# Splitting the per-channel-group max/min statistics of the residual stream into smaller VectorE steps across the attention pipeline

A Trainium2 kernel in raw Bass, reviewed for correctness before it was run.

## The reference

~~~python
import numpy as np
import jax
import jax.numpy as jnp
def _softmax(x, axis=-1):
    return jax.nn.softmax(x, axis=axis)
def _gelu(x):
    return jax.nn.gelu(x, approximate=True)
def _silu(x):
    return jax.nn.silu(x)
def _sigmoid(x):
    return jax.nn.sigmoid(x)
def _layernorm(x, axis=-1, eps=1e-05):
    m = jnp.mean(x, axis=axis, keepdims=True)
    v = jnp.var(x, axis=axis, keepdims=True)
    return (x - m) / jnp.sqrt(v + eps)
def _scatter_add(tgt, idx, src, axis=0):
    return tgt.at[idx].add(src)
def _segment_sum(src, seg, n):
    return jax.ops.segment_sum(src, seg, n)
kernel_name = 'mk_flamingo_gated_d1_seqx_r2_4460f4'
def setup_inputs(seed: int=0):
    np.random.seed(seed)
    _w = jnp.asarray
    def _rec_inputs():
        import jax
        import jax.numpy as jnp
        _rk = jax.random.key(seed)
        x = -0.0002928 + 1 * jax.random.normal(jax.random.fold_in(_rk, 1), (4, 1024, 512), jnp.float32)
        _lenS = 1024 - jax.random.randint(jax.random.fold_in(_rk, 7), (4,), 0, max(1, 1024 // 4) + 1, jnp.int32)
        _lenS2 = 1024 - jax.random.randint(jax.random.fold_in(_rk, 8), (4,), 0, max(1, 1024 // 4) + 1, jnp.int32)
        _ctx_1024P = jax.random.normal(jax.random.fold_in(_rk, 11), (4, 16, 512), jnp.float32)
        _ctx_1024c = jax.random.dirichlet(jax.random.fold_in(_rk, 511), 0.3 * jnp.ones((16,), jnp.float32), (4, 1024))
        _ctx_1024t = jnp.einsum('bsk,bkd->bsd', _ctx_1024c, _ctx_1024P)
        _ctx_1024t = _ctx_1024t * jax.lax.rsqrt(jnp.mean(jnp.square(_ctx_1024t)) + 1e-12) * 0.953939
        ctx_1024 = -1.39393e-06 + 0.999914 * (_ctx_1024t + 0.3 * jax.random.normal(jax.random.fold_in(_rk, 611), (4, 1024, 512), jnp.float32))
        _g = jax.random.normal(jax.random.fold_in(_rk, 9001), (2, 1), jnp.float32)
        _g = jnp.sign(_g) * jnp.maximum(jnp.abs(_g), 1.0) + (_g == 0) * 1.0
        g_xattn = _g[0]
        g_ffn = _g[1]
        return (x, ctx_1024, g_xattn, g_ffn)
    x, ctx_1024, g_xattn, g_ffn = _rec_inputs()
    def _L0_xattn_setup():
        import jax, jax.numpy as jnp
        import numpy as np
        ROPE_BASE = 10000.0
        def rotate_half(x):
            d = x.shape[-1] // 2
            return jnp.concatenate([-x[..., d:], x[..., :d]], axis=-1)
        def rope_cos_sin(seq_len, head_dim, dtype=jnp.float32):
            inv_freq = 1.0 / ROPE_BASE ** (jnp.arange(0, head_dim, 2, dtype=jnp.float32) / head_dim)
            t = jnp.arange(seq_len, dtype=jnp.float32)
            freqs = jnp.outer(t, inv_freq)
            emb = jnp.concatenate([freqs, freqs], axis=-1)
            return (jnp.cos(emb).astype(dtype), jnp.sin(emb).astype(dtype))
        def alibi_slopes(num_heads):
            return jnp.asarray([2.0 ** (-8.0 * i / num_heads) for i in range(1, num_heads + 1)], dtype=jnp.float32)
        key = jax.random.key(seed)
        k1, k2, k3 = jax.random.split(key, 3)
        B, T, H = (2, 1024, 512)
        return {'q': jax.random.normal(k1, (B, T, H), dtype=jnp.float32), 'k': jax.random.normal(k2, (B, T, H), dtype=jnp.float32), 'v': jax.random.normal(k3, (B, T, H), dtype=jnp.float32), 'num_heads': 16}
    _L0_xattn_all = _L0_xattn_setup()
    _L0_xattn_in = {k: v for k, v in _L0_xattn_all.items() if k in ()}
    del _L0_xattn_all
    def _L0_ffn_setup():
        import jax, jax.numpy as jnp
        import numpy as np
        BLOCK = 32
        W_BITS = 4
        ACT_BITS = 16
        def act_qdq(x):
            qmax = 2.0 ** (ACT_BITS - 1) - 1.0
            scale = jnp.maximum(jnp.max(jnp.abs(x)) / qmax, 1e-12)
            return jnp.clip(jnp.round(x / scale), -qmax - 1.0, qmax) * scale
        def fixed_qdq_u16(x):
            scale = 1.0 / 65536.0
            return jnp.clip(jnp.round(x / scale), 0.0, 65535.0) * scale
        def lpbq_dequant(w):
            O, I = w.shape
            qmax = 2.0 ** (W_BITS - 1) - 1.0
            wb = w.reshape(O, I // BLOCK, BLOCK)
            s = jnp.maximum(jnp.max(jnp.abs(wb), axis=-1, keepdims=True) / qmax, 1e-12)
            wq = jnp.clip(jnp.round(wb / s), -qmax - 1.0, qmax) * s
            return wq.reshape(O, I)
        key = jax.random.key(seed)
        k1, k2, k3, k4 = jax.random.split(key, 4)
        B, S, H, I = (2, 2048, 512, 1536)
        x = jax.random.normal(k1, (B, S, H), jnp.float32)
        w_gate = jax.random.normal(k2, (I, H), jnp.float32) * 0.02
        w_up = jax.random.normal(k3, (I, H), jnp.float32) * 0.02
        w_down = jax.random.normal(k4, (H, I), jnp.float32) * 0.02
        return {'x': x, 'w_gate': w_gate, 'w_up': w_up, 'w_down': w_down}
    _L0_ffn_all = _L0_ffn_setup()
    _L0_ffn_in = {k: v for k, v in _L0_ffn_all.items() if k in ('w_gate', 'w_up', 'w_down')}
    del _L0_ffn_all
    return {'x': x, 'ctx_1024': ctx_1024, 'g_xattn': g_xattn, 'g_ffn': g_ffn, 'L0_ffn_w_gate': _L0_ffn_in['w_gate'], 'L0_ffn_w_up': _L0_ffn_in['w_up'], 'L0_ffn_w_down': _L0_ffn_in['w_down']}
def reference(x, ctx_1024, g_xattn, g_ffn, L0_ffn_w_gate, L0_ffn_w_up, L0_ffn_w_down):
    import jax
    import jax.numpy as jnp
    def _L0_xattn_ref(q, k, v, num_heads):
        import jax, jax.numpy as jnp
        import numpy as np
        ROPE_BASE = 10000.0
        def rotate_half(x):
            d = x.shape[-1] // 2
            return jnp.concatenate([-x[..., d:], x[..., :d]], axis=-1)
        def rope_cos_sin(seq_len, head_dim, dtype=jnp.float32):
            inv_freq = 1.0 / ROPE_BASE ** (jnp.arange(0, head_dim, 2, dtype=jnp.float32) / head_dim)
            t = jnp.arange(seq_len, dtype=jnp.float32)
            freqs = jnp.outer(t, inv_freq)
            emb = jnp.concatenate([freqs, freqs], axis=-1)
            return (jnp.cos(emb).astype(dtype), jnp.sin(emb).astype(dtype))
        def alibi_slopes(num_heads):
            return jnp.asarray([2.0 ** (-8.0 * i / num_heads) for i in range(1, num_heads + 1)], dtype=jnp.float32)
        B, T, H = q.shape
        nh = num_heads
        hd = H // nh
        q = q.reshape(B, T, nh, hd)
        k = k.reshape(B, T, nh, hd)
        v = v.reshape(B, T, nh, hd)
        cos, sin = rope_cos_sin(T, hd, q.dtype)
        cos = cos[None, :, None, :]
        sin = sin[None, :, None, :]
        q = q * cos + rotate_half(q) * sin
        k = k * cos + rotate_half(k) * sin
        rel = jnp.arange(T)[None, :] - jnp.arange(T)[:, None]
        bias = alibi_slopes(nh)[:, None, None] * rel.astype(q.dtype)
        scale = 1.0 / jnp.sqrt(jnp.asarray(hd, dtype=q.dtype))
        scores = jnp.einsum('bqhd,bkhd->bhqk', q, k) * scale + bias[None]
        attn = jax.nn.softmax(scores, axis=-1)
        out = jnp.einsum('bhqk,bkhd->bqhd', attn, v)
        return out.reshape(B, T, H)
    def _L0_ffn_ref(x, w_gate, w_up, w_down):
        import jax, jax.numpy as jnp
        import numpy as np
        BLOCK = 32
        W_BITS = 4
        ACT_BITS = 16
        def act_qdq(x):
            qmax = 2.0 ** (ACT_BITS - 1) - 1.0
            scale = jnp.maximum(jnp.max(jnp.abs(x)) / qmax, 1e-12)
            return jnp.clip(jnp.round(x / scale), -qmax - 1.0, qmax) * scale
        def fixed_qdq_u16(x):
            scale = 1.0 / 65536.0
            return jnp.clip(jnp.round(x / scale), 0.0, 65535.0) * scale
        def lpbq_dequant(w):
            O, I = w.shape
            qmax = 2.0 ** (W_BITS - 1) - 1.0
            wb = w.reshape(O, I // BLOCK, BLOCK)
            s = jnp.maximum(jnp.max(jnp.abs(wb), axis=-1, keepdims=True) / qmax, 1e-12)
            wq = jnp.clip(jnp.round(wb / s), -qmax - 1.0, qmax) * s
            return wq.reshape(O, I)
        x = act_qdq(x)
        up = act_qdq(x @ lpbq_dequant(w_up).T)
        gate = act_qdq(x @ lpbq_dequant(w_gate).T)
        sig = fixed_qdq_u16(jax.nn.sigmoid(gate))
        gate = act_qdq(gate * sig)
        o = act_qdq(gate * up)
        return o @ lpbq_dequant(w_down).T
    x = x + jnp.tanh(g_xattn[0]) * _L0_xattn_ref(_layernorm(x, axis=-1), ctx_1024, ctx_1024, 16)
    x = x + jnp.tanh(g_ffn[0]) * _L0_ffn_ref(_layernorm(x, axis=-1), L0_ffn_w_gate, L0_ffn_w_up, L0_ffn_w_down)
    return x
_drawn_inputs = setup_inputs
def setup_inputs(seed=0):
    import zlib
    import numpy as np
    out = dict(_drawn_inputs(seed))
    spreads = {}
    factors = {}
    for name, (base, spread) in spreads.items():
        noise = np.random.default_rng([zlib.crc32(name.encode()), seed]).standard_normal(out[name].shape)
        drawn = base * np.exp(spread * noise) if base else spread * noise
        out[name] = jnp.asarray(drawn.astype(out[name].dtype))
    for name, factor in factors.items():
        out[name] = (out[name] * factor).astype(out[name].dtype)
    return out
~~~

## The kernel before

This version passed the check below.

Parts that the change does not touch are left out, as marked.

~~~python
from contextlib import ExitStack
import concourse.bass as bass
import numpy as np
from concourse import mybir
ALU = mybir.AluOpType
ACT = mybir.ActivationFunctionType
AX = mybir.AxisListType
F32 = mybir.dt.float32
F32R = mybir.dt.float32r
F16 = mybir.dt.float16
I16 = mybir.dt.int16
U16 = mybir.dt.uint16
RMAX = bass.bass_isa.ReduceOp.max
B, T, H, NH, HD, I = 4, 1024, 512, 16, 32, 1536
N = B * T
NT = N // 128
OT = I // 128
CC = H // 128
NCH = N // 512
MAGIC = 12582912.0
QMAX = 32767.0
SCALE = float(np.float32(1.0) / np.sqrt(np.float32(HD)))
NQ = B * NH // 4
NHALF = 2 * NQ
LEAD = 3
class Program:
# ... lines 27 to 31 left out
    def sem(self, name):
        if name not in self.sems:
            self.sems[name] = self.ctx.enter_context(self.nc.semaphore(name))
# ... lines 35 to 80 left out
    def maxabs(self, o, i, *w):
        return self.op("dve", lambda e: e.tensor_reduce(o, i, AX.X, ALU.max, apply_absolute_value=True), w)
    def rowmax(self, o, i, *w):
        return self.op("dve", lambda e: e.tensor_reduce(o, i, AX.X, ALU.max), w)
    def rowmin(self, o, i, *w):
        return self.op("dve", lambda e: e.tensor_reduce(o, i, AX.X, ALU.min), w)
    def product_max(self, o, a, b, acc, *w):
# ... lines 88 to 104 left out
def flamingo_block_kernel(nc, x, ctx_in, gx, gf, wg, wu, wd, cos_d, sin_d, id_d, bias_d, out):
    with ExitStack() as ctx:
        P = Program(nc, ctx)
        A = Arena(nc)
# ... lines 109 to 130 left out
def build(nc, ctx, P, A, x, ctx_in, gx, gf, wg, wu, wd, cos_d, sin_d, id_d, bias_d, out):
    x2_d = nc.dram_tensor("x2_scratch", (N, H), F32).ap()
    gate_d = nc.dram_tensor("gate_scratch", (OT, 128, N), F32).ap()
    up_d = nc.dram_tensor("up_scratch", (OT, 128, N), F32).ap()
    wt_d = [[nc.dram_tensor(f"wt{m}{j}_scratch", (128, OT, H), F16).ap() for j in range(2)] for m in range(3)]
# ... lines 136 to 140 left out
    quad = [ctx.enter_context(nc.psum_tensor(f"quad{i}", [128, 1024], F32)) for i in range(4)]
# ... lines 142 to 166 left out
    NXL, NWL, NWQ, NP = 4, 3, 2, 4
# ... lines 168 to 173 left out
    QA = [A(f"QA{i}", [128, 2 * T], F32R) for i in range(4)]
    KA = [A(f"KA{i}", [128, 2 * T], F32R) for i in range(4)]
# ... lines 176 to 184 left out
    st2 = A("st2", [128, 8, 4, 6], F32)
    rmx = A("rmx", [128, 8, 4], F32)
    rmn = A("rmn", [128, 8, 4], F32)
    ya = [A(f"ya{i}", [128, 8], F32) for i in range(4)]
    wsc = A("wsc", [128, 12 * 16], F32)
# ... lines 190 to 210 left out
    def rstd(mv, rs, a, last):
        s = slice(8 * a, 8 * a + 8)
        t = P.ts("dve", nwt[0][:, :], mv[:, s, 1], 1e-5, None, ALU.add, None, last, rstd_done[0])
        t0 = P.tt("pool", nwt[1][:, :], nwt[0][:, :], half[:, :], ALU.pow, t, t_half)
# ... lines 215 to 226 left out
    def ln1_steps(first, last):
        a, z = 8 * first, 8 * last
        for n in range(a, z + 3):
# ... lines 230 to 232 left out
            if n >= a + 3:
# ... lines 234 to 237 left out
                if m % 8 == 7:
                    t = yield from rstd(mv1, rs1, m // 8, st_free[m % 2])
                    c = slice(m - 7, m + 1)
                    t_rs1[m // 8] = P.stt(nm1[:, c], mv1[:, c, 0], -1.0, rs1[:, c], ALU.mult, ALU.mult, t)
            yield
# ... lines 243 to 252 left out
    def weight_steps(m):
# ... lines 254 to 270 left out
        def rest(n, h, s, ps, th):
            tl = P.tt("dve", wh[h][1][:, :], ps[:, 0:512], wh[h][0][:, :], ALU.subtract, th, wh_free[h][1])
            slot_free[s] = tl
            for i, tw in ((0, th), (1, tl)):
                if m < 2:
                    dst, src = wt_d[m][i][:, n, :], wh[h][i][:, :]
                else:
                    ct, pc = n // 3, n % 3
                    dst = wt_d[m][i][:, 4 * pc:4 * pc + 4, 128 * ct:128 * ct + 128]
# ... lines 280 to 291 left out
        t_rc = P.recip(wrc[:, :], wsc[:, :], t, sc_free[0])
        t_mx = P.rowmax(wmx[:, 4 * m:4 * m + 1], wsc[:, :], t)
        yield
        t_mx = P.op("pool", lambda e: e.partition_all_reduce(wmx[:, 4 * m + 1:4 * m + 2], wmx[:, 4 * m:4 * m + 1], 128, RMAX), [t_mx])
# ... lines 296 to 300 left out
        t = P.recip(wmx[:, 4 * m + 3:4 * m + 4], wmx[:, 4 * m + 2:4 * m + 3], t)
        t_sc = P.ts("dve", wsc[:, :], wsc[:, :], wmx[:, 4 * m + 3:4 * m + 4], None, ALU.mult, None, t)
        for k in range(14):
            if k + 2 < 12:
                load(k + 2)
            late = []
            if k >= 2:
                n = k - 2
                c, h = n % NWQ, n % 2
                s, ps = slot()
                for a in range(4):
                    tp = P.tr(ps[:, 128 * a:128 * a + 128], wq[c][:, 128 * a:128 * a + 128], ident[:, :],
                              scaled[n], slot_free[s], t_id, sig=a == 3)
                wq_free[c] = tp
                th = P.act(wh[h][0][:, :], ps[:, 0:512], ACT.Copy, tp, wh_free[h][0])
                late.append(lambda: rest(n, h, s, ps, th))
            if k < 12:
                late.append(lambda: rounded(k))
            yield lambda: [f() for f in late]
    t_cg, t_xg = [None] * NQ, [None] * NQ
    xg_free = [None] * 4
    cg_free = [None] * 3
    t_rope = [[None, None] for _ in range(NQ)]
    xn_free = [None]
    t1_free = [None, None]
    t2_free = [None]
    hi_free = [(), ()]
    def load_context(p):
        b, c, k = p // 4, slice(128 * (p % 4), 128 * (p % 4) + 128), p % 3
        t_cg[p] = P.dma(f"cg{k}", cg[k][:, :, :], cr[b, :, :, c], cg_free[k])
    def load_x_columns(p):
        b, c, k = p // 4, slice(128 * (p % 4), 128 * (p % 4) + 128), p % 4
        t_xg[p] = P.dma(f"xg{k}", xg[k][:, :, :], xr[b, :, :, c], xg_free[k])
    def normalize(p, first, last):
        b, k = p // 4, p % 4
        for i in range(first, last):
            n = 8 * b + i
            t = P.act(xn[:, i, :], xg[k][:, i, :], ACT.Identity, t_xg[p], t_rs1[b], xn_free[0],
                      scale=rs1[:, n:n + 1], bias=nm1[:, n:n + 1])
        return t
    def rope(p, w, ts_, eng="pool"):
        src = cg[p % 3] if w else xn
        v = src[:, :, :].rearrange("p i (h d) -> p i h d", d=HD)
        o1 = t1[w][:, :, :].rearrange("p i (h d) -> p i h d", d=HD)
        o2 = t2[:, :, :].rearrange("p i (h d) -> p i h d", d=HD)
        cb = cos[:, :, :].unsqueeze(2).to_broadcast([128, 8, 4, HD])
        sb = sin[:, :, :].unsqueeze(2).to_broadcast([128, 8, 4, HD])
        ta = P.tt(eng, o1, v, cb, ALU.mult, ts_, t_cs, t1_free[w])
        yield
        P.tt(eng, o2[:, :, :, 0:16], v[:, :, :, 16:32], sb[:, :, :, 0:16], ALU.mult, t2_free[0])
        tb = P.tt(eng, o2[:, :, :, 16:32], v[:, :, :, 0:16], sb[:, :, :, 16:32], ALU.mult)
        yield
        t = P.tt(eng, t1[w][:, :, :], t1[w][:, :, :], t2[:, :, :], ALU.add, ta, tb)
        t2_free[0] = t
        if w == 0:
            xn_free[0] = tb
        t_rope[p][w] = t
        yield
    t_hl = [[None, None] for _ in range(NQ)]
    def transposed(p, w, half):
        s, ps = slot()
        for i in range(4):
            tp = P.tr(ps[:, 128 * i:128 * i + 128], t1[w][:, 4 * half + i, :], ident[:, :], t_rope[p][w], slot_free[s], t_id, sig=i == 3)
        if half:
            t1_free[w] = tp
        c = slice(512 * half, 512 * half + 512)
        th = P.act(hi[w][:, c], ps, ACT.Copy, tp, *hi_free[w])
        def later():
            slot_free[s] = tl = P.tt("dve", lo[w][:, c], ps, hi[w][:, c], ALU.subtract, th, *hi_free[w])
            t_hl[p][w] = (th, tl)
        return later
    buf_free = [None] * 4
    t_stack = [[None] * 4 for _ in range(NQ)]
    def stack(p, h):
        (qh, ql), (kh, kl) = t_hl[p]
        k, a = 2 * (p % 2) + h // 2, h % 2
        r = slice(32 * h, 32 * h + 32)
        c = slice(a * T, a * T + T)
        qd = QA[k][:, :].bitcast(F32).rearrange("p (c a q) -> p a c q", c=2, a=2)[:, a]
        for n, (qs_, tq, ks_, tk) in enumerate(((hi, qh, hi, kh), (hi, qh, lo, kl), (lo, ql, hi, kh))):
            rows = slice(32 * n, 32 * n + 32)
            P.dma(f"st{2 * k + a}", qd[rows], qs_[0][r, :].bitcast(F32).rearrange("p (c q) -> p c q", c=2), tq, buf_free[k])
            P.dma(f"st{2 * k + a}", KA[k][rows, c].bitcast(F32), ks_[1][r, :].bitcast(F32), tk, buf_free[k])
        for i in range(2):
            b = 16 * i + 4 * (p % 4) + h
            t = P.dma(f"st{2 * k + a}", KA[k][96 + i:97 + i, c].bitcast(F32), biasr[b:b + 1, :].bitcast(F32), t_bias, *t_aux[k])
        t_stack[p][h] = t
        if h == 3:
            for w in range(2):
                hi_free[w] = t_stack[p]
    cm_free = [None, None]
    crow_free = [None, None]
    t_max = [None] * NHALF
    t_c = [None] * NHALF
    def max_step(H, n):
        p, qc, c, qt, h = H // 2, H % 2, n % 2, n // 2 % 4, n // 8
        j, a = h // 2, h % 2
        k = 2 * (p % 2) + j
        q0 = T * qc + 512 * a + 128 * qt
        sl, ps = slot()
        tp = P.mm(ps, QA[k][0:98, q0:q0 + 128], KA[k][0:98, a * T + 512 * c:a * T + 512 * c + 512], True, True,
                  slot_free[sl], t_stack[p][h], *t_aux[k], sig=True)
        t = P.rowmax(cm[H % 2][:, c, 4 * h + qt:4 * h + qt + 1], ps, tp, cm_free[H % 2])
        slot_free[sl] = t
        if n == 31:
            t = P.tt("dve", cm[H % 2][:, 0, :], cm[H % 2][:, 0, :], cm[H % 2][:, 1, :], ALU.max, t)
        t_max[H] = t
    def row_of_maxima(H):
        p, qc, k = H // 2, H % 2, H % 2
        sl, ps = slot()
        tp = P.mm(ps[0:16, 0:128], cm[k][:, 0, :], ident[:, :], True, True, slot_free[sl], t_max[H], t_id, sig=True)
        cm_free[k] = tp
        t = P.act(crow[k][:, :], ps[0:16, 0:128], ACT.Copy, tp, crow_free[k], scale=-1.0)
        slot_free[sl] = t
        for j in range(2):
            row = QA[2 * (p % 2) + j][98:99, T * qc:T * qc + T].bitcast(F32).rearrange("o (n q) -> o n q", q=128)
            t_c[H] = P.dma(f"crow{k}", row, crow[k][8 * j:8 * j + 8, :].bitcast(F32), t, t_max[H], eng="act")
        crow_free[k] = t_c[H]
    S_free = [None, None]
    P_free = [()] * NP
    n_step = [0]
    t_sum = {}
    Ps_free = [None, None]
    def scores(H, kt, h, pb):
        p, qc, j, a = H // 2, H % 2, h // 2, h % 2
        k = 2 * (p % 2) + j
        tp = P.mm(score[a], KA[k][0:99, a * T + 128 * kt:a * T + 128 * kt + 128],
                  QA[k][0:99, T * qc + 512 * a:T * qc + 512 * a + 512], True, True, S_free[a], t_c[H], sig=True)
        t = P.act(Pb[pb][:, h, :], score[a], ACT.Exp, tp, *P_free[pb], scale=SCALE)
        S_free[a] = t
        if qc == 1 and kt == 7:
            buf_free[k] = tp
        return t
    def pair_sum(H, n, b0, b1, t0, t1_):
        t_sum[(H, n)] = P.tt("pool", Ps[n % 2][:, :, :], Pb[b0][:, :, :], Pb[b1][:, :, :], ALU.add, t0, t1_, Ps_free[n % 2])
        for k in (b0, b1):
            P_free[k] = P_free[k] + (t_sum[(H, n)],)
    num_free, den_free, t_num = [None], [None], [None]
    numT_free, denT_free = [None], [None]
    t_numT, t_denT = {}, {}
    def pv_step(H, kt, pb, te):
        p, qc = H // 2, H % 2
        for h in range(4):
            tp = P.mm(num[32 * h:32 * h + 32, :], cg[p % 3][:, kt, 32 * h:32 * h + 32], Pb[pb][:, h, :], kt == 0, kt == 7,
                      num_free[0], te, t_cg[p], sig=h == 3)
        P_free[pb] = P_free[pb] + (tp,)
        t_num[0] = tp
    def num_out(H):
        if H % 2 == 1:
            cg_free[H // 2 % 3] = t_num[0]
        num_free[0] = t_numT[H] = P.act(numT[:, :], num, ACT.Copy, t_num[0], numT_free[0])
    def den_step(H, n):
        for h in range(4):
            td = P.mm(den[32 * h:32 * h + 32, :], ones[:, :], Ps[n % 2][:, h, :], n == 0, n == 3,
                      den_free[0], t_sum[(H, n)], t_ones, sig=h == 3)
        Ps_free[n % 2] = td
        if n == 3:
            den_free[0] = t_denT[H] = P.act(denT[:, :], den, ACT.Copy, td, denT_free[0])
    x2s_free = [()]
    rdn_free = [None, None]
    t_x2 = {}
    t_store = [None] * NQ
    t_rdn = [None, None]
    def post_den(H):
        qc = H % 2
        sl, ps = slot()
        for i in range(4):
            tp = P.tr(ps[:, 128 * i:128 * i + 128], denT[:, 128 * i:128 * i + 128], ident[:, :], slot_free[sl], t_denT[H], sig=i == 3)
        denT_free[0] = tp
        def later():
            d = ps.rearrange("p (i c) -> p i c", c=128)
            slot_free[sl] = t = P.recip(rdn[qc][:, :, :], d[:, :, 0::32], tp, rdn_free[qc])
            t_rdn[qc] = P.ts("dve", rdn[qc][:, :, :], rdn[qc][:, :, :], tg[:, 0:1], None, ALU.mult, None, t, t_tg)
        return later
    def post_num(H):
        p, qc = H // 2, H % 2
        b, g, k = p // 4, p % 4, p % 4
        y = x2s[:, 4 * qc:4 * qc + 4, :]
        sl, ps = slot()
        for i in range(4):
            tp = P.tr(ps[:, 128 * i:128 * i + 128], numT[:, 128 * i:128 * i + 128], ident[:, :], slot_free[sl], t_numT[H], sig=i == 3)
        numT_free[0] = tp
        def later():
            v = ps.rearrange("p (i h d) -> p i h d", i=4, d=HD)
            t = P.tt("dve", y.rearrange("p i (h d) -> p i h d", d=HD), v,
                     rdn[qc][:, :, :].unsqueeze(3).to_broadcast([128, 4, 4, HD]), ALU.mult, tp, t_rdn[qc], *x2s_free[0])
            slot_free[sl] = t
            rdn_free[qc] = t
            t_x2[H] = P.tt("pool", y, y, xg[k][:, 4 * qc:4 * qc + 4, :], ALU.add, t)
            if qc == 1:
                xg_free[k] = t_x2[H]
                t_store[p] = P.dma("x2s", x2r[b, :, :, 128 * g:128 * g + 128], x2s[:, :, :], t_x2[H - 1], t_x2[H])
        return later
    st2_free = [None]
    t_st2 = [None]
    def post_stats(p, part):
        g, y = p % 4, x2s
        if part < 2:
            for i in range(4 * part, 4 * part + 4):
                t = P.op("dve", lambda e, i=i: e.bn_stats(st2[:, i, g, :], y[:, i, :]), [t_x2[2 * p], t_x2[2 * p + 1], st2_free[0]])
        elif part == 2:
            t = P.rowmax(rmx[:, :, g], y[:, :, :], t_x2[2 * p + 1], st2_free[0])
        else:
            t = P.rowmin(rmn[:, :, g], y[:, :, :], t_x2[2 * p + 1], st2_free[0])
            x2s_free[0] = (t, t_store[p])
        t_st2[0] = t
    t_ym = [None]
    t_rs2 = [None] * B
    ya_free = [None]
    def ln2(b):
        s = slice(8 * b, 8 * b + 8)
        ta = P.rowmax(ya[0][:, :], rmx[:, :, :], t_st2[0], ya_free[0])
        tb = P.rowmin(ya[1][:, :], rmn[:, :, :], t_st2[0])
        for i in range(8):
            t = P.op("dve", lambda e, i=i: e.bn_aggr(mv2[:, 8 * b + i, :], st2[:, i, :, :].rearrange("p g s -> p (g s)")), [t_st2[0]])
        st2_free[0] = t
        yield
        t_rs2[b] = tr = yield from rstd(mv2, rs2, b, t)
        t = P.tt("dve", ya[2][:, :], ya[0][:, :], mv2[:, s, 0], ALU.subtract, ta, t)
        t = P.tt("dve", ya[3][:, :], mv2[:, s, 0], ya[1][:, :], ALU.subtract, tb)
        t = P.tt("dve", ya[0][:, :], ya[2][:, :], ya[3][:, :], ALU.max, t)
        t = P.tt("dve", ymax[:, s], ya[0][:, :], rs2[:, s], ALU.mult, t, tr)
        ya_free[0] = t
        t_ym[0] = t
        yield
    def side():
        for i in range(NWL):
            wl_free[i] = xl_free[i]
        wq_free[0] = xl_free[NWL]
        for m in range(3):
            yield from weight_steps(m)
    gq_at = A.end - 2 * OT * N
    gq = nc.alloc_sbuf_tensor_at("gq", [128, OT, N], I16, offset=gq_at)
    A.at = early
    Wg = [A(f"Wg{i}", [128, OT, H], F16) for i in range(2)]
    NXF = 4
    xf = [A(f"xf{i}", [128, H], F32) for i in range(NXF)]
    A.at = start_of_phase
    x_hi = A("x_hi", [128, CC, N], F16)
    x_lo = A("x_lo", [128, CC, N], F16)
    NEV, GW = 3, 1024
    ev = [A(f"ev{i}", [128, GW], F32) for i in range(NEV)]
    after_x = A.at
    assert A.at <= gq_at <= early
    xf_free = [None] * NXF
    t_xf = {}
    t_xt = {}
    t_x = [None] * NT
    xq_free = [None, None]
    def load_x(n):
        k = n % NXF
        t_xf[n] = P.dma(f"xf{k}", xf[k][:, :], x2_d[128 * n:128 * n + 128, :], xf_free[k], *t_stack[NQ - 1], *t_store[4 * (n // 8):4 * (n // 8) + 4])
    def centre_x(n):
        k = n % NXF
        t_xf[n] = P.ts("dve", xf[k][:, :], xf[k][:, :], mv2[:, n, 0:1], rs2[:, n:n + 1], ALU.subtract, ALU.mult, t_xf[n], t_rs2[n // 8])
    def early_loads():
        for i in range(2):
            t = P.dma("Wg", Wg[i][:, :, :], wt_d[0][i], *t_stack[NQ - 1], *t_w[0])
        for n in range(NXF):
            load_x(n)
            centre_x(n)
        return t
    rope_k, rope_q, t_xn = {}, {}, {}
    def prepare(p, at):
        if at == 1 and p > 2:
            load_context(p)
            load_x_columns(p)
        if at == 4:
            rope_k[p] = rope(p, 1, t_cg[p])
        if at in (4, 6, 8):
            next(rope_k[p])
        if at == 6:
            while t_rs1[p // 4] is None:
                finish(side_step())
        if 6 <= at < 10:
            t_xn[p] = normalize(p, 2 * (at - 6), 2 * (at - 6) + 2)
        if at == 10:
            rope_q[p] = rope(p, 0, t_xn[p])
        if at in (10, 12, 14):
            next(rope_q[p])
    load_context(0)
    t_cs = [P.dma("cs", cos[:, :, :], cos_d), P.dma("cs", sin[:, :, :], sin_d)][1]
    t_aux = []
    for i in range(4):
        t_aux.append([P.act(QA[i][96:128, :], half[96:128, 0:1].to_broadcast([32, 2 * T]), ACT.Copy, t_half, scale=0.0, bias=1.0),
                      P.fill("dve", KA[i][96:128, :].bitcast(F32), 1.0)])
    for _ in rope(0, 1, t_cg[0]):
        pass
    steps = ln1_steps(0, 1)
    for _ in range(4):
        next(steps)
    load_x_columns(0)
    for _ in steps:
        pass
    staged = Pb[NP - 1][0:32, 0:2, :].rearrange("p a n -> p (a n)")
    t = P.dma("bias", staged, bias_d)
    t_bias = P.act(biasr[:, :], staged, ACT.Copy, t)
    P_free[NP - 1] = (t_bias,)
    load_context(1)
    load_x_columns(1)
    for _ in rope(0, 0, normalize(0, 0, 8), "dve"):
        pass
    for i in range(4):
        transposed(0, 1 - i // 2, i % 2)()
    for h in range(4):
        stack(0, h)
    load_context(2)
    load_x_columns(2)
    jobs = [ln1_steps(1, B), side()]
    def side_step():
        while jobs:
            try:
                return next(jobs[0])
            except StopIteration:
                jobs.pop(0)
    def finish(f):
        if f is not None:
            f()
    prev, later = None, None
    pending = []
    for g in range(-8 - LEAD, 8 * NHALF + 10):
        hf, s = g // 8, g % 8
        m = g + 8 + LEAD
        p, qc = hf // 2, hf % 2
        inside = 0 <= hf < NHALF
        hm, im = m // 8, m % 8
        maxima = 0 <= hm < NHALF
        if maxima:
            max_step(hm, 4 * im)
        finish(later)
        if g < -2:
            prepare(1, 2 * (g + 12))
            prepare(1, 2 * (g + 12) + 1)
        elif 0 <= hf and p + 2 < NQ:
            prepare(p + 2, 8 * qc + s)
        for task in list(pending):
            if next(task, task) is task:
                pending.remove(task)
        if hf > 0 and qc == 0 and s in (3, 4, 5, 6) and p + 1 < NQ:
            stack(p + 1, s - 3)
        if 0 <= g < 4:
            stack(1, g)
        if hf == NHALF - 1 and s == 6:
            t_wg = early_loads()
        if inside:
            pb = n_step[0] % NP
            n_step[0] += 1
            te = [scores(hf, s, 0, pb), scores(hf, s, 1, pb)]
        if maxima:
            max_step(hm, 4 * im + 1)
        if prev is not None:
            pv_step(*prev)
        if maxima:
            max_step(hm, 4 * im + 2)
        if 1 <= hm <= NHALF and im == (1 if maxima else 0):
            row_of_maxima(hm - 1)
        if inside:
            te += [scores(hf, s, 2, pb), scores(hf, s, 3, pb)]
        later = None
        if s == 3 and 1 <= hf <= NHALF:
            later = post_den(hf - 1)
        elif s == 4 and 1 <= hf <= NHALF:
            later = post_num(hf - 1)
        elif hf >= 0 and qc == 1 and s in (2, 5) and p + 2 < NQ:
            later = transposed(p + 2, 1, s // 5)
        elif hf > 0 and qc == 0 and s in (1, 2) and p + 1 < NQ:
            later = transposed(p + 1, 0, s - 1)
        elif -4 <= g < 0:
            later = transposed(1, 1 - (g + 4) // 2, g % 2)
        elif hf >= 0:
            later = side_step()
        if maxima:
            max_step(hm, 4 * im + 3)
        if s == 0 and 1 <= hf <= NHALF:
            num_out(hf - 1)
        if s % 2 == 0:
            n = s // 2 + (2 if s < 4 else -2)
            h = hf - 1 if s < 4 else hf
            if 0 <= h < NHALF:
                den_step(h, n)
        prev = None
        if inside:
            P_free[pb] = ()
            if s % 2 == 1:
                pair_sum(hf, s // 2, before[2], pb, before[3], te[3])
            prev = before = (hf, s, pb, te[3])
        part = 8 * qc + s - 5
        if 0 <= part < 4 and 1 <= p <= NQ:
            post_stats(p - 1, part)
        if part == 4 and 1 <= p <= NQ and p % 4 == 0:
            pending.append(ln2(p // 4 - 1))
    finish(later)
    while jobs:
        finish(side_step())
    for task in pending:
        for _ in task:
            pass
    n_red, n_qs = [0], [0]
    def scalar():
        k = n_qs[0]
        n_qs[0] += 1
        return qs[:, k:k + 1]
    def global_max(src, *w):
        a, b = red[2 * n_red[0]], red[2 * n_red[0] + 1]
        n_red[0] += 1
        t = P.rowmax(a[:, :], src, *w)
        t = P.op("pool", lambda e: e.partition_all_reduce(b[:, :], a[:, :], 128, RMAX), [t])
        return b, t
    def quant_scale(b, f, t, *w):
        s, r = scalar(), scalar()
        if f is None:
            t = P.ts("dve", s, b[:, :], 1.0 / QMAX, 1e-12, ALU.mult, ALU.max, t)
            t = P.recip(r, s, t)
            return s, r, t
        v, r0 = scalar(), scalar()
        t = P.ts("dve", v, b[:, :], f, 1.0 / QMAX, ALU.mult, ALU.mult, t, *w)
        t = P.ts("dve", s, v, 1e-12, None, ALU.max, None, t)
        t = P.recip(r0, s, t)
        t = P.tt("dve", r, r0, f, ALU.mult, t)
        return s, r, t
    end = [(n, v) for n, v in P.count.items()]
    b0, t = global_max(ymax[:, :], t_ym[0])
    sx, rx, t_sx = quant_scale(b0, None, t)
    fg = scalar()
    fu = scalar()
    P.tt("dve", fg, sx, wmx[:, 2:3], ALU.mult, t_sx)
    t_f = P.tt("dve", fu, sx, wmx[:, 6:7], ALU.mult)
    def quant_x(n):
        k = n % NXF
        t_xt[n] = P.ts("dve", xf[k][:, :], xf[k][:, :], rx, MAGIC, ALU.mult, ALU.add, t_xf[n], t_sx)
    def split_x(n):
        k = n % NXF
        z = n % 2
        ps = quad[3][:, 512 * z:512 * z + 512]
        for a in range(4):
            tp = P.tr(ps[:, 128 * a:128 * a + 128], xf[k][:, 128 * a:128 * a + 128], ident[:, :], t_xt[n], xq_free[z], *end, sig=a == 3)
        xf_free[k] = tp
        src = ps.rearrange("p (a n) -> p a n", a=4)
        c = slice(128 * n, 128 * n + 128)
        th = P.act(x_hi[:, :, c], src, ACT.Copy, tp, bias=-MAGIC)
        tl = P.stt(x_lo[:, :, c], src, MAGIC, x_hi[:, :, c], ALU.subtract, ALU.subtract, th)
        xq_free[z] = tl
        t_x[n] = tl
    q_free = [None] * 4
    ev_free = [()] * NEV
    n_ev = [0]
    def project(W, tw, wslot, ot, cp, dst_d, nq):
        z, e = n_ev[0] % nq, n_ev[0] % NEV
        n_ev[0] += 1
        for h in range(2):
            c0 = 1024 * cp + 512 * h
            mms = [(W[0], x_hi, c) for c in range(CC)] + [(W[0], x_lo, c) for c in range(CC)] + [(W[1], x_hi, c) for c in range(CC)]
            for n, (w_, x_, c) in enumerate(mms):
                tp = P.mm(quad[z][:, 512 * h:512 * h + 512], w_[:, wslot, 128 * c:128 * c + 128], x_[:, c, c0:c0 + 512],
                          n == 0, n == 11, q_free[z], tw, t_x[c0 // 128 + 3], sig=n == 11)
        t = P.act(ev[e][:, :], quad[z][:, :], ACT.Copy, tp, *ev_free[e])
        q_free[z] = t
        m = P.maxabs(mxt[:, 4 * ot + cp:4 * ot + cp + 1], ev[e][:, :], t)
        d = P.dma(f"ev{e}", dst_d[ot, :, 1024 * cp:1024 * cp + 1024], ev[e][:, :], t)
        ev_free[e] = (m, d)
        return tp, m, d
    for n in range(NXF):
        quant_x(n)
    for n in range(8):
        split_x(n)
        if n + NXF < 8:
            load_x(n + NXF)
        if 2 <= n < 6:
            centre_x(n + 2)
            quant_x(n + 2)
    A.at = after_x
    NGT, NSG = 3, 2
    Wu = [[A(f"Wu{i}{j}", [128, 1, H], F16) for j in range(2)] for i in range(2)]
    gt = [A(f"gt{i}", [128, GW], F32) for i in range(NGT)]
    sgm = [A(f"sgm{i}", [128, GW], F32) for i in range(NSG)]
    sgq = [A(f"sgq{i}", [128, GW], U16) for i in range(NSG)]
    gab = [A(f"gab{i}", [128, GW], I16) for i in range(2)]
    assert A.at <= gq_at, (A.at, gq_at)
    Wu_free = [None, None]
    t_wu = [None, None]
    def load_wu(ot):
        k = ot % 2
        for i in range(2):
            t_wu[k] = P.dma(f"Wu{k}", Wu[k][i][:, 0, :], wt_d[1][i][:, ot, :], Wu_free[k], *end)
    t_gd, t_ud = {}, {}
    for cp in range(4):
        for ot in range(OT):
            if (cp, ot) == (3, 6):
                load_wu(0)
            _, m, t_gd[(ot, cp)] = project(Wg, t_wg, ot, ot, cp, gate_d, 3)
            if cp < 3:
                n = 8 * cp + 8 + ot
                if ot < 8:
                    load_x(n)
                if 1 <= ot < 9:
                    centre_x(n - 1)
                    quant_x(n - 1)
                if 2 <= ot < 10:
                    split_x(n - 2)
    q_free[3] = xq_free[1]
    gate_done = m
    bg, t = global_max(mxt[:, :], m)
    sg, rg, t_sg = quant_scale(bg, fg, t, t_f)
    Wd_first = nc.alloc_sbuf_tensor_at("Wd0", [128, OT, H], F16, offset=after_x + 4 * 2 * H)
    gt_free = [None] * NGT
    sgm_free = [None] * NSG
    sgq_free = [None] * NSG
    gab_free = [None, None]
    t_gt, t_gq = {}, {}
    f2 = scalar()
    t_f2 = P.ts("dve", f2, sg, 1.0 / 65536.0, None, ALU.mult, None, t_sg)
    def view(n):
        return gq[:, n // 4, GW * (n % 4):GW * (n % 4) + GW]
    def load_gate(n):
        k = n % NGT
        t_gt[n] = P.dma(f"gt{k}", gt[k][:, :], gate_d[n // 4, :, GW * (n % 4):GW * (n % 4) + GW],
                        gt_free[k], t_gd[(n // 4, n % 4)], *end)
    def sigmoid(n, *w):
        k = n % NSG
        t = P.act(sgm[k][:, :], view(n), ACT.Sigmoid, t_gq[n], sgm_free[k], t_sg, scale=sg)
        t = P.ts("dve", sgq[k][:, :], sgm[k][:, :], 65536.0, 65535.0, ALU.mult, ALU.min, t, sgq_free[k])
        sgm_free[k] = t
        return t
    def absolute(o, i, on_act, *w):
        if on_act:
            return P.act(o, i, ACT.Abs, *w)
        return P.stt(o, i, -1.0, i, ALU.mult, ALU.max, *w)
    def gate_a(n):
        k, z = n % NSG, n % 2
        t_gq[n] = P.act(view(n), gt[n % NGT][:, :], ACT.Copy, t_gt[n], t_sg, scale=rg)
        gt_free[n % NGT] = t_gq[n]
        ts_ = sigmoid(n)
        t = absolute(gab[z][:, :], view(n), n % 12 in (0, 2, 5, 7, 10), t_gq[n], gab_free[z])
        t = P.product_max(sgm[k][:, :], gab[z][:, :], sgq[k][:, :], mxg[:, n:n + 1], t, ts_)
        sgm_free[k] = sgq_free[k] = gab_free[z] = t
        return t
    def gate_b(n, r2, t_r2):
        k = n % NSG
        t = sigmoid(n)
        t = P.stt(view(n), sgq[k][:, :], r2, view(n), ALU.mult, ALU.mult, t, t_r2)
        sgq_free[k] = t
        t_gq[n] = t
    load_gate(0)
    load_gate(1)
    LATE = 14
    step, done = 0, 0
    for ot in range(OT):
        if ot + 1 < OT:
            load_wu(ot + 1)
        for cp in range(4):
            tp, m, t_ud[(ot, cp)] = project(Wu[ot % 2], t_wu[ot % 2], 0, ot, cp, up_d, 4)
            step += 1
            until = 48 * step // 28 if step <= 28 else 48 + (48 - LATE) * (step - 28) // 20
            for n in range(done, until):
                if n < 48:
                    if n + 2 < 48:
                        load_gate(n + 2)
                    ta = gate_a(n)
                else:
                    if n == 48:
                        b2, t = global_max(mxg[:, :], ta)
                        s2, r2, t_r2 = quant_scale(b2, f2, t, t_f2)
                    gate_b(n - 48, r2, t_r2)
            done = until
            if step == 32:
                P.dma("Wd", Wd_first[:, :, :], wt_d[2][0], *gt_free, *t_w[2])
        Wu_free[ot % 2] = tp
    up_mm = tp
    bu, t = global_max(mxt[:, :], m)
    su, ru, t_su = quant_scale(bu, fu, t, t_f)
    end = [(n, v) for n, v in P.count.items()]
    for n in range(48 - LATE, 52 - LATE):
        gate_b(n, r2, t_r2)
    gt_at = after_x + 4 * 2 * H
    A.at = start_of_phase
    NUF, NUQ, NXR = 4, 3, 3
    uf = [A(f"uf{i}", [128, GW], F32) for i in range(NUF)]
    uq = [A(f"uq{i}", [128, GW], I16) for i in range(NUQ)]
    oh = [A(f"oh{i}", [128, OT, 512], F16) for i in range(2)]
    ol_ = [A(f"ol{i}", [128, OT, 512], F16) for i in range(2)]
    oq = [A(f"oq{i}", [128, 512], I16) for i in range(2)]
    xr2 = [A(f"xr2{i}", [128, H], F32) for i in range(NXR)]
    assert A.at <= gt_at
    A.at = gt_at
    A.at += 2 * OT * H
    Wd = [Wd_first, A("Wd1", [128, OT, H], F16)]
    assert A.at <= gq_at, (A.at, gq_at)
    prt = [ol_[0][:, 4 * i:4 * i + 4, :].rearrange("p a n -> p (a n)").bitcast(F32) for i in range(2)]
    pab = [ol_[1][:, 2 * i:2 * i + 2, :].rearrange("p a n -> p (a n)").bitcast(I16) for i in range(2)]
    uf_free = [None] * NUF
# ... lines 891 to 898 left out
    def load_product(n):
        load_up(n, n // 4, slice(GW * (n % 4), GW * (n % 4) + GW), GW)
    for n in range(NUF - 1):
        load_product(n)
    pab_free = [None, None]
    for n in range(48):
# ... lines 905 to 911 left out
        uf_free[k] = t
        if n % 2 == 1 and 52 - LATE + n // 2 < 48:
            gate_b(52 - LATE + n // 2, r2, t_r2)
        tg_ = absolute(pab[z], view(n), n % 16 * 9 % 16 < 9, pab_free[z], t_gq[n], *end)
# ... lines 916 to 922 left out
    def load_o(ch, ot):
        load_up((ch, ot), ot, slice(512 * ch, 512 * ch + 512), 512)
    todo = [(ch, ot) for ch in range(NCH) for ot in range(OT)]
    for n in range(NUF - 1):
# ... lines 927 to 960 left out
    def down(ch, i):
        n = 4 * ch + i
        k, z, xb = ch % 2, n % 8, n % NXR
        ps = quad[z // 2][:, 512 * (z % 2):512 * (z % 2) + 512]
        sl = slice(128 * i, 128 * i + 128)
        m = 0
        for ot in range(OT):
# ... lines 968 to 988 left out
_INS = ['x', 'ctx_1024', 'g_xattn', 'g_ffn', 'L0_ffn_w_gate', 'L0_ffn_w_up', 'L0_ffn_w_down']
def constants():
# ... lines 991 to 997 left out
    row = slope.astype(np.float32).astype(np.float64)[:, None] * (np.arange(T) - (T - 1))[None, :] / SCALE
    part = lambda a: (a.astype(np.float32).view(np.uint32) & np.uint32(0xFFFFF000)).view(np.float32)
    top = part(row)
    rest = part(row - top)
    return {"cos": tab(cos), "sin": tab(sin), "ident": np.eye(128, dtype=np.float32),
            "alibi": np.concatenate([top, rest], axis=0)}
def kernel(**inputs):
# ... lines 1005 to 1011 left out
    for name, a in {**given, **constants()}.items():
        arrays[f"in_{name}_dram"] = a
        args.append(nc.dram_tensor(f"in_{name}_dram", a.shape, _mybir.dt.from_np(a.dtype), kind="ExternalInput").ap())
    args.append(nc.dram_tensor("out_0_dram", (B, T, H), _mybir.dt.float32, kind="ExternalOutput").ap())
# ... lines 1016 to 1019 left out
~~~

## The change

The second layernorm needs, for each row, the bn_stats and the largest and smallest value of the updated residual `x2s`. Previously one long `rowmax` and one long `rowmin` over all eight row tiles ran in two slots of the software pipeline. Each is now cut into two halves of four row tiles, giving six shorter parts, so that score evacuation and PSUM slot release wait less behind a long VectorE reduction. `ln2` moves to the slot after the last part.

~~~diff
--- before.py
+++ after.py
@@ -497,13 +497,14 @@
         g, y = p % 4, x2s
         if part < 2:
             for i in range(4 * part, 4 * part + 4):
                 t = P.op("dve", lambda e, i=i: e.bn_stats(st2[:, i, g, :], y[:, i, :]), [t_x2[2 * p], t_x2[2 * p + 1], st2_free[0]])
-        elif part == 2:
-            t = P.rowmax(rmx[:, :, g], y[:, :, :], t_x2[2 * p + 1], st2_free[0])
         else:
-            t = P.rowmin(rmn[:, :, g], y[:, :, :], t_x2[2 * p + 1], st2_free[0])
-            x2s_free[0] = (t, t_store[p])
+            c = slice(4 * (part % 2), 4 * (part % 2) + 4)
+            f, o = (P.rowmax, rmx) if part < 4 else (P.rowmin, rmn)
+            t = f(o[:, c, g], y[:, c, :], t_x2[2 * p + 1], st2_free[0])
+            if part == 5:
+                x2s_free[0] = (t, t_store[p])
         t_st2[0] = t
     t_ym = [None]
     t_rs2 = [None] * B
     ya_free = [None]
@@ -684,11 +685,11 @@
             if s % 2 == 1:
                 pair_sum(hf, s // 2, before[2], pb, before[3], te[3])
             prev = before = (hf, s, pb, te[3])
         part = 8 * qc + s - 5
-        if 0 <= part < 4 and 1 <= p <= NQ:
+        if 0 <= part < 6 and 1 <= p <= NQ:
             post_stats(p - 1, part)
-        if part == 4 and 1 <= p <= NQ and p % 4 == 0:
+        if part == 6 and 1 <= p <= NQ and p % 4 == 0:
             pending.append(ln2(p // 4 - 1))
     finish(later)
     while jobs:
         finish(side_step())
~~~

## The check

The check is the build for the chip, then a run in the instruction-level simulator with its race detector on. The run must end, and the outputs must be finite and agree with the reference within bounds. The ways it can end:

A. it passes
B. a data race: two accesses to the same memory (SBUF, PSUM or DRAM) that nothing orders, a PSUM bank conflict among them
C. a semaphore race: a wait that different increments can meet, or an increment or clear that is not ordered with a wait and can change what the wait sees
D. deadlock or hang: instructions wait on each other for ever, whether the build finds the cycle, the simulator stops, or the run times out
E. NaN or inf turns up in an output or on the way
F. wrong values: finite, but they differ from the reference by more than the check allows
G. a read of memory that was never written or still holds another tile's data, or an access out of bounds
H. the build refuses the kernel: no space, an operand or instruction that the hardware rules do not allow, or a check of the builder such as low-precision accumulation
I. the chip stops the program with an error

## The review, before the run

**Shapes and indices.** `c = slice(4 * (part % 2), ...)` gives rows 0:4 for parts 2 and 4, and 4:8 for parts 3 and 5. `part < 4` selects `rowmax` into `rmx`; otherwise `rowmin` goes into `rmn`. The input `[128, 4, 128]` reduces to `[128, 4]`, matching `o[:, c, g]`. Over six parts every column of `rmx` and `rmn` is covered. Safe.

**Release of `x2s`.** `x2s_free[0]` is set in part 5, at `qc == 1, s == 2`. The next writer is the closure from `post_num`, which is created at `s == 4` and run at `s == 5`. It waits on `*x2s_free[0]`. The token is the last VectorE read and the tuple includes the store. Safe for pairs followed by another pair.

**`st2`, `rmx`, `rmn`.** `ln2` is queued at `s == 3` and takes its first step at `s == 4`. There it reads `t_st2[0]` (now part 5) and sets `st2_free`. The next `post_stats` is in the next pair at `qc == 0, s == 5`. Safe. The scratch in `rstd` sees `ln2` two steps later than before, which does not bring it nearer to the earlier `ln1` work.

**Trip count of the pipeline loop (least trusted).** The schedule is `part = 8 * qc + s - 5`, driven by `for g in range(-8 - LEAD, 8 * NHALF + 10)`. The change leaves that range alone.
- `NQ = 16` and `NHALF = 32`, so the last trip is `g = 265`.
- There `hf = 33`, `s = 1`, `p = 16 = NQ`, `qc = 1`, so `part = 8 + 1 - 5 = 4`.
- The old code needed part 4 as its final slot, for `ln2(3)`, and the `+ 10` tail ended exactly there.
- The new code needs part 5 at `g = 266` and part 6 at `g = 267`. Neither trip exists; the tail would have to be `+ 12`.

For `p` = 1 to 15 all parts run, because the loop continues. For the drain at `p == NQ`:
- part 5 of pair 15 is skipped, so `rmn[:, 4:8, 3]` keeps the values of pair 11;
- `part == 6` is never met, so `pending.append(ln2(3))` never happens. The loop `for task in pending` after the main loop cannot run a task that was never queued.

**Consequence.** `ln2(3)` is the only writer of `mv2[:, 24:32]`, `rs2[:, 24:32]` and `ymax[:, 24:32]` in the visible code. `t_rs2[3]` stays `None`, and the wait helpers accept `None` (first-use tokens such as `slot_free` and `xf_free` are also `None`). The build therefore has no reason to object, and nothing waits for a missing increment, so there is no hang.

`global_max(ymax[:, :], t_ym[0])` then reduces all 32 columns with the token from `ln2(2)`. Eight of those columns were never written and hold the simulator's NaN fill. That feeds `partition_all_reduce`, then `quant_scale`, and so `sx`, `rx`, `fg` and `fu`.

Even if the reduction dropped NaN, `centre_x(n)` for n = 24..31 uses unwritten `mv2` and `rs2` as per-partition scalars. Its rows would enter `x_hi` and the projections as NaN.

**Race detector.** The missing work has no writer, so no unordered pair arises. The semaphore protocol is unchanged, since the new operations go through the same `P.op` counters.

**Space, operands and numerics.** No allocation changes and no new operand kind appears. Max and min are exact under splitting.

The cause is a read of unwritten SBUF. Because that memory is filled with NaN, the expected first symptom is a non-finite value at the `ymax` reduction. A report naming the unwritten read itself is the main alternative.

Chances: A 2%, B 2%, C 1%, D 1%, E 62%, F 5%, G 25%, H 1%, I 1%.

Forecast: E

## The result

The version read memory that it had not written, or went out of bounds.

~~~text
RuntimeError: Attempt to read data for sbuf tensor ymax_62 (id: 19) accessed memory that's partially uninitialized
~~~

## The repair

A later version passed the same check. Against the failing version:

~~~diff
--- before.py
+++ after.py
@@ -613,19 +613,19 @@
             try:
                 return next(jobs[0])
             except StopIteration:
                 jobs.pop(0)
     def finish(f):
         if f is not None:
             f()
     prev, later = None, None
     pending = []
-    for g in range(-8 - LEAD, 8 * NHALF + 10):
+    for g in range(-8 - LEAD, 8 * NHALF + 12):
         hf, s = g // 8, g % 8
         m = g + 8 + LEAD
         p, qc = hf // 2, hf % 2
         inside = 0 <= hf < NHALF
         hm, im = m // 8, m % 8
         maxima = 0 <= hm < NHALF
         if maxima:
             max_step(hm, 4 * im)
         finish(later)
~~~

## Why

The fault is that the split adds two slots to the statistics schedule but not to the loop that drives it. The loop in the failing version is `for g in range(-8 - LEAD, 8 * NHALF + 10):`. With `NQ = 16` and `NHALF = 32` its last trip is `g = 265`, where `hf = 33`, `s = 1`, `p = 16` and `qc = 1`. There `part = 8 * qc + s - 5` is 8 + 1 - 5 = 4.

Before the change that last trip was exactly enough. Part 3 ran at `g = 264`, and at `g = 265` the test `if part == 4 and 1 <= p <= NQ and p % 4 == 0:` queued `ln2(3)`. The loop `for task in pending:` after the main loop then ran it to its end.

After the change the parts go up to 5 and the queueing test is `part == 6`. For the last pair these fall on `g = 266` and `g = 267`, which the range does not reach. Two things go missing:
- Part 5 of pair 15, which would write `rmn[:, 4:8, 3]`.
- The call `pending.append(ln2(3))`. Draining `pending` afterwards cannot run a task that was never put there.

The earlier batches are not affected. For `p` = 4, 8 and 12 the loop goes on past parts 5 and 6, so `ln2(0)`, `ln2(1)` and `ln2(2)` are queued.

In the code shown, `ln2` is the only place that writes `ymax`, through `ymax[:, s]` with `s = slice(8 * b, 8 * b + 8)`. Without `ln2(3)`, columns 24 to 31 are never written. Nothing waits for them either: `t_ym[0]` still holds the token from `ln2(2)`, so the build and the waits go through. The next reader is `b0, t = global_max(ymax[:, :], t_ym[0])`, whose `P.rowmax` takes the whole tensor. Three quarters are written and one quarter is not, which is what the message says: `ymax_62` is "partially uninitialized".

The other gaps come later in code order. Columns 24:32 of `mv2` and `rs2` are first read by `centre_x(24)`, which sits in the gate projection at `cp` = 2, `ot` = 1. The run stopped before any such report.

The repair has one changed line: `8 * NHALF + 10` becomes `8 * NHALF + 12`. The last trip is now `g = 267`, with `s = 3` and part 6. Part 5 runs at `g = 266`, `ln2(3)` is queued at `g = 267`, and the drain after the loop runs it. An end of `+ 11` would run part 5 but still never queue `ln2(3)` (not run). The two new trips add little else: `den_step` at `s = 2` is guarded by `0 <= h < NHALF` with `h = 32`, and `later` can only come from `side_step()`.

This is a cure, because the missing work is now issued; it does not merely write the columns to quiet the check. The split in `post_stats` and the new part numbers are unchanged in the repair, and the check passed with them in place.

The evidence does not show the declaration of `ymax`, which is in a part left out. That it has 32 columns follows from the slices in `ln2`, which reach column 31, and from the read of the whole tensor that passes when they are all written.

## On a chip

It would do harm on a chip too. The statistics and normalising factors of batch 3 would be whatever those bytes of SBUF held, so its rows would be wrong, and the stray `ymax` columns could also spoil the quantisation scale shared by all rows. This rests on the code, which never issues `ln2(3)`; what unwritten SBUF holds on a chip is not shown.

## The review in hindsight

The review named the cause, the missing trips and the tensor, but chose E instead of G. The step that decided the cause was working out the last trip, `g = 265`, and finding that "part 5 at `g = 266` and part 6 at `g = 267`" do not exist.

The step that went wrong is "Because that memory is filled with NaN, the expected first symptom is a non-finite value at the `ymax` reduction." It expected the NaN fill to be noticed as a value before the read itself was refused, and kept a report of the unwritten read only as "the main alternative". The kernel code cannot settle how the simulator reports such a read; the tool message does, since it objects to the access. The review's own sentence "The cause is a read of unwritten SBUF" already matched the wording of G, and the forecast would have been better placed on it.

## What to carry to other kernels

When a change adds stages to a software pipeline, work out the last trip of the driving loop and check that the last item still meets its final stage. Earlier items hide the gap, because the loop goes on past them. Check work queued by an equality test such as `part == 6` above all: if the trip is missing the work silently never exists, and a token left from the previous item lets the reader go ahead. In the simulator, reading a tensor of which only part was written can stop the run at the read, before any NaN is reported.
